# A change to a kernel

A Trainium2 kernel in Tile for eight cores. Each change is traced through the code before it is run; then its result is given, and at the end why.

## The inputs

From the reference program:

~~~python
kernel_name = 'mk_conv_preact_d2_conv_nchw256_f6e5a5'
~~~

The reference program's inputs, by name, type and shape, before any split over the cores:

~~~text
x: bfloat16 [1, 256, 96, 96]
L0_conv_Wq: bfloat16 [256, 256]
L0_conv_bq: bfloat16 [256]
L0_conv_Wk: bfloat16 [256, 256]
L0_conv_bk: bfloat16 [256]
L0_conv_Wv: bfloat16 [256, 256]
L0_conv_bv: bfloat16 [256]
L1_conv_Wc: bfloat16 [256, 256]
L1_conv_bc: bfloat16 [256]
L1_conv_Woff: bfloat16 [4, 2, 256]
L1_conv_boff: bfloat16 [4, 2]
L1_conv_Wwt: bfloat16 [4, 256]
L1_conv_bwt: bfloat16 [4]
~~~

## The kernel

This version passes the check below.

~~~python
import numpy as np
import ml_dtypes
import concourse.bass as bass
import concourse.tile as tile
from concourse import mybir
from concourse.libnrt import PhysicalAddress, logical_to_physical_core_id
from concourse.replica_groups import get_dma_mask_from_physical
BF = mybir.dt.bfloat16
F16 = mybir.dt.float16
F32 = mybir.dt.float32
U32 = mybir.dt.uint32
ALU = mybir.AluOpType
ACT = mybir.ActivationFunctionType
AX = mybir.AxisListType
POOL = mybir.EngineType.Pool
MAGIC = 12582912.0
NPIX = 9216
GN_N = 8.0 * NPIX
QOFF = 1040.0
def input_shard_spec():
    return {}
def _trig(n):
    th = 2.0 * np.pi * np.asarray(n, np.float64) / 96.0
    return np.stack([np.ones_like(th), np.cos(th), np.sin(th), np.cos(2 * th), np.sin(2 * th)], 0)
def _tables():
    bf = ml_dtypes.bfloat16
    ar = np.arange(128)
    ca = np.zeros((128, 256), bf)
    ca[:, 0:128] = np.eye(128)
    same = ar[:, None] // 32 == ar[None, :] // 32
    ca[:, 128:256] = same
    pos = np.arange(2304).reshape(18, 128)
    by, bx = _trig(pos // 96), _trig(pos % 96)
    full = (by[:, None] * bx[None, :]).reshape(25, 18, 128)
    ch = np.zeros((128, 128 + 18 * 32), np.float16)
    ch[:, 0:128] = np.eye(128)
    bas = np.zeros((128, 18, 32))
    bas[:, :, 0:25] = full.transpose(2, 1, 0)
    ch[:, 128:] = bas.reshape(128, 576)
    al = np.array([1.0, 2.0, 2.0, 1.0, 1.0])
    ys = _trig(96.0 * np.arange(7) / 7.0)
    dr = al[:, None] * ys
    di = np.zeros((5, 7))
    di[3], di[4] = -ys[4], ys[3]
    gre = dr[:, None, :, None] * dr[None, :, None, :] - di[:, None, :, None] * di[None, :, None, :]
    gim = dr[:, None, :, None] * di[None, :, None, :] + di[:, None, :, None] * dr[None, :, None, :]
    gre, gim = gre.reshape(5, 5, 49), gim.reshape(5, 5, 49)
    aq = np.zeros((32, 4, 128), np.float32)
    for q in range(4):
        ph = q * np.pi / 2
        c, s, c2 = np.round(np.cos(ph)), np.round(np.sin(ph)), np.round(np.cos(2 * ph))
        T = np.zeros((5, 5))
        T[0, 0] = 1
        T[1, 1], T[1, 2] = c, -s
        T[2, 1], T[2, 2] = s, c
        T[3, 3] = T[4, 4] = c2
        aq[0:25, q, 0:49] = np.einsum("bk,bps->kps", T, gre).reshape(25, 49) / NPIX
        aq[0:25, q, 64:113] = np.einsum("bk,bps->kps", T, gim).reshape(25, 49) / NPIX
    c2 = np.zeros((16, 128), np.float32)
    c2[ar // 8, ar] = 1
    c1 = np.zeros((128, 577), np.float32)
    c1[:, 0:128] = same
    k49 = np.arange(49)
    for a in (0, 64):
        for b in (0, 64):
            c1[a + k49, 128 + b + k49] = 1.0 / 16
    c1[:, 256:384] = ar[:, None] // 4 == ar[None, :] // 4
    c1[:, 384:512] = aq.transpose(1, 0, 2).reshape(128, 128)
    c1[ar, 512 + ar // 8] = 1
    c1[:, 528:544] = (ar[:, None] % 4 == np.arange(16)[None, :] // 4)
    c1[0:49, 544] = -QOFF
    c1[:, 545:577] = ar[:, None] == 4 * np.arange(32)[None, :]
    yy = np.arange(96)[None, :] - 96.0 * np.arange(7)[:, None] / 7.0
    d1 = (1 + 2 * sum(np.cos(2 * np.pi * k * yy / 96) for k in (1, 2, 3))) / 7.0
    dd = (d1[:, None, :, None] * d1[None, :, None, :]).reshape(49, 96, 96)
    g = np.zeros((8, 128, 1152), np.float16)
    pb = np.zeros((8, 128, 18), np.float32)
    for r in range(8):
        rows = np.concatenate([32 * b + 4 * r + np.arange(4) for b in range(3)])
        v = dd[:, rows, :].reshape(49, 3, 3, 128).transpose(0, 2, 1, 3).reshape(49, 1152)
        g[r, 0:49] = v
        g[r, 64:113] = v
        py = np.repeat(rows, 96).reshape(9, 128).T
        px = np.tile(np.arange(96), 12).reshape(9, 128).T
        pb[r] = (np.stack([px, py], -1) * (96.0 / 95.0) - 0.5).reshape(128, 18)
    return ca, ch, c1, c2, g, pb
def kernel(tc, ins, outs):
    nc = tc.nc
    out = outs[0]
    groups = [list(range(8))]
    ca_np, ch_np, c1_np, c2_np, g_np, pb_np = _tables()
    ca_d = nc.inline_tensor(ca_np, name="k_ca")
    ch_d = nc.inline_tensor(ch_np, name="k_ch")
    c1_d = nc.inline_tensor(c1_np, name="k_c1")
    c2_d = nc.inline_tensor(c2_np, name="k_c2")
    g_d = nc.inline_tensor(g_np, name="k_g")
    pb_d = nc.inline_tensor(pb_np, name="k_pb")
    t2 = nc.dram_tensor("t2", [97 * 96 * 2, 256], BF)
    pid = nc.sync.partition_id()
    ordered = {mybir.EngineType.PE, mybir.EngineType.DVE, mybir.EngineType.Activation}
    with (
        tc.sbuf_pool(name="cst", bufs=1) as cst,
        tc.sbuf_pool(name="wrk", bufs=1) as wrk,
    ):
        ca = cst.tile([128, 256], BF, name="ca")
        ident, gmb = ca[:, 0:128], ca[:, 128:256]
        nc.scalar.dma_start(out=ca[:], in_=ca_d[:])
        xs = [wrk.tile([128, 1152], BF, name="xs%d" % i) for i in range(2)]
        xsv = ins["x"].rearrange("o (r c) (q y) w -> (o r) (c q) (y w)", r=8, q=4)
        for i in range(2):
            nc.sync.dma_start(out=xs[i][:], in_=xsv[bass.ds(pid, 1), :, i * 1152:(i + 1) * 1152].rearrange("o p f -> p (o f)"))
        c1 = cst.tile([128, 577], F32, name="c1")
        nc.sync.dma_start(out=c1[:], in_=c1_d[:])
        ch = cst.tile([128, 704], F16, name="ch")
        nc.sync.dma_start(out=ch[:], in_=ch_d[:])
        gm, pairm, sameq, aq = c1[:, 0:128], c1[:, 128:256], c1[:, 256:384], c1[:, 384:512]
        gsel, maskq, qbias = c1[:, 512:528], c1[:, 528:544].rearrange("p (q m) -> p q m", q=4), c1[:, 544:545]
        sel32 = c1[:, 545:577]
        ident16, basis = ch[:, 0:128], ch[:, 128:704].rearrange("p (t m) -> p t m", t=18)
        wnat = {}
        def load_w(nme):
            w = wrk.tile([128, 2, 256], BF, name="n" + nme[-2:])
            nc.sync.dma_start(out=w[:], in_=ins[nme].rearrange("(k p) c -> p k c", p=128))
            wnat[nme] = w
        load_w("L0_conv_Wq")
        xp = wrk.tile([128, 2, 3, 384], BF, name="xp")
        xpv = ins["x"].rearrange("o (k p) (b r j) w -> p (o k) b r (j w)", p=128, b=3, r=8)
        for h in range(2):
            nc.sync.dma_start(out=xp[:, h], in_=xpv[:, h, :, bass.ds(pid, 1), :].rearrange("p b r f -> p b (r f)"))
        load_w("L0_conv_Wv")
        rows = cst.tile([1, 780], BF, name="rows")
        nc.sync.dma_start(out=rows[:, 0:256], in_=ins["L0_conv_bq"][:].unsqueeze(0))
        nc.sync.dma_start(out=rows[:, 524:780], in_=ins["L0_conv_bv"][:].unsqueeze(0))
        gt = cst.tile([128, 3, 384], F16, name="gt")
        nc.sync.dma_start(out=gt[:].rearrange("p t f -> p (t f)"), in_=g_d[bass.ds(pid, 1)].rearrange("o p f -> p (o f)"))
        load_w("L1_conv_Wc")
        c2 = cst.tile([16, 128], F32, name="c2")
        nc.sync.dma_start(out=c2[:], in_=c2_d[:])
        gselT = c2[:]
        pbt = cst.tile([128, 9, 2], F32, name="pbt")
        nc.sync.dma_start(out=pbt[:].rearrange("p a f -> p (a f)"), in_=pb_d[bass.ds(pid, 1)].rearrange("o p f -> p (o f)"))
        wfn = wrk.tile([12, 256], BF, name="wfn")
        nc.sync.dma_start(out=wfn[0:8, :], in_=ins["L1_conv_Woff"].rearrange("k o c -> (k o) c"))
        nc.sync.dma_start(out=wfn[8:12, :], in_=ins["L1_conv_Wwt"][:, :])
        nc.sync.dma_start(out=rows[:, 256:512], in_=ins["L1_conv_bc"][:].unsqueeze(0))
        nc.sync.dma_start(out=rows[:, 512:520], in_=ins["L1_conv_boff"].rearrange("k o -> (k o)").unsqueeze(0))
        nc.sync.dma_start(out=rows[:, 520:524], in_=ins["L1_conv_bwt"][:].unsqueeze(0))
        wT = {n: cst.tile([128, 2, 256], BF, name="t" + n[-2:]) for n in ("L0_conv_Wv", "L0_conv_Wq", "L1_conv_Wc")}
        wqr = cst.tile([128, 2, 3, 256], BF, name="wqr")
        bqr = cst.tile([1, 3, 256], BF, name="bqr")
        wfT = cst.tile([128, 2, 12], BF, name="wfT")
        ones = cst.tile([128, 128], BF, name="ones")
        nc.gpsimd.memset(ones[:], 1.0)
        warm = wrk.tile([128, 2], F32, name="warm")
        nc.vector.memset(warm[:], 1.0)
        zz = wrk.tile([128, 512], BF, name="zz")
        nc.vector.memset(zz[:], 0.0)
        st1 = wrk.tile([128, 2, 2], F32, name="st1")
        xT = wrk.tile([128, 3, 3, 256], BF, name="xT")
        vT = wrk.tile([128, 3, 3, 256], BF, name="vT")
        pay = wrk.tile([128, 32], F16, name="pay")
        r8 = wrk.tile([32, 8, 2], F32, name="r8")
        stat = wrk.tile([128, 2], F32, name="stat")
        wv = wrk.tile([128, 2, 256], BF, name="wv")
        nm1 = wrk.tile([128, 2], BF, name="nm1")
        bvr = wrk.tile([1, 256], BF, name="bvr")
        coef = wrk.tile([128, 8, 32], F16, name="coef")
        coefv = coef[:].rearrange("p r c -> p (r c)")
        x1 = wrk.tile([128, 2, 3, 3, 128], BF, name="x1")
        x1T0 = [wrk.tile([128, 256], BF, name="x1T0%d" % b) for b in range(3)]
        x1T = [None] + [wrk.tile([128, 3, 256], BF, name="x1T%d" % t) for t in (1, 2)]
        acc = wrk.tile([128, 2, 2, 3], F32, name="acc")
        s16 = wrk.tile([16, 4], F32, name="s16")
        r16 = wrk.tile([16, 8, 4], F32, name="r16")
        t2v = t2[:].rearrange("(e s) c -> e s c", s=2)
        with (
            tc.psum_pool(name="psX", bufs=2) as psX,
            tc.psum_pool(name="psT", bufs=2) as psT,
            tc.psum_pool(name="psS", bufs=1) as psS,
            tc.psum_pool(name="psQ", bufs=1) as psQ,
            tc.sbuf_pool(name="wA", bufs=1) as wA,
            tc.sbuf_pool(name="wB", bufs=2) as wB,
            tc.manual_schedule(engines=ordered),
        ):
            TT, TS, RED, CP = nc.vector.tensor_tensor, nc.vector.tensor_scalar, nc.vector.tensor_reduce, nc.vector.tensor_copy
            nc.scalar.activation(out=warm[:, 1:2], in_=warm[:, 0:1], func=ACT.Sqrt)
            wm = psQ.tile([128, 3, 512], F32, name="pQ")
            wmv = wm[:].rearrange("p a b -> p (a b)")
            def heat(n):
                for _ in range(n):
                    nc.tensor.matmul(wmv[:, 0:512], lhsT=zz[:, 0:128], rhs=zz[:], start=True, stop=True)
            heat(8)
            psum = psS.tile([128, 128], F32, name="sm")
            ssq = wA.tile([128, 2], F32, name="ssq")
            junk = wA.tile([128, 1152], BF, name="junk")
            junk2 = wA.tile([128, 128], F32, name="junk2")
            negm = wA.tile([128, 1], F32, name="negm")
            ext = wA.tile([128, 2, 2], F32, name="ext")
            for i in range(2):
                for n in range(9):
                    nc.tensor.matmul(psum[:], lhsT=gmb, rhs=xs[i][:, n * 128:(n + 1) * 128], start=(i + n == 0), stop=(i == 1 and n == 8))
            nc.scalar.activation(out=junk[:], in_=xs[0][:], func=ACT.Square, accum_out=ssq[:, 0:1])
            dj = wA.tile([128, 1152], BF, name="dj")
            def extreme(k, i):
                TS(dj[:], xs[i][:], 1.0 - 2.0 * k, -3.0e38, ALU.mult, ALU.max, accum_out=ext[:, k, i:i + 1])
            extreme(0, 0)
            extreme(1, 0)
            TS(junk2[:], psum[:], -1.0 / GN_N, None, ALU.mult, ALU.add, accum_out=negm[:])
            extreme(0, 1)
            extreme(1, 1)
            m4 = wA.tile([128, 4], F32, name="m4")
            mn = wA.tile([128, 4], F32, name="mn")
            m2e = wA.tile([128, 1], F32, name="m2e")
            mm = wA.tile([128, 2], F32, name="mm")
            ab = wA.tile([128, 2304], F32, name="ab")
            for i in range(4):
                nc.scalar.activation(out=ab[:, i * 576:(i + 1) * 576], in_=xs[i // 2][:, (i % 2) * 576:(i % 2 + 1) * 576], func=ACT.Abs, bias=negm[:])
            nc.scalar.activation(out=junk[:], in_=xs[1][:], func=ACT.Square, accum_out=ssq[:, 1:2])
            RED(mn[:, 0:1], ab[:, 0:576], AX.X, ALU.min, negate=True)
            RED(mm[:], ext[:], AX.X, ALU.max)
            RED(mn[:, 1:2], ab[:, 576:1152], AX.X, ALU.min, negate=True)
            TS(m4[:, 0:1], mm[:, 0:1], negm[:], None, ALU.add)
            TS(m4[:, 1:2], mm[:, 1:2], negm[:], None, ALU.subtract)
            TS(m2e[:], negm[:], negm[:], -1e-5, ALU.mult, ALU.add)
            CP(stat[:, 1:2], negm[:])
            RED(mn[:, 2:3], ab[:, 1152:1728], AX.X, ALU.min, negate=True)
            RED(m4[:, 2:3], mn[:, 0:3], AX.X, ALU.max)
            RED(m4[:, 3:4], ab[:, 1728:2304], AX.X, ALU.min, negate=True)
            heat(6)
            def wtrans(nme):
                p = psX.tile([128, 2, 256], BF, name="px")
                for ko in range(2):
                    for kc in range(2):
                        nc.tensor.transpose(p[:, kc, ko * 128:(ko + 1) * 128], wnat[nme][:, ko, kc * 128:(kc + 1) * 128], ident)
                nc.scalar.copy(wT[nme][:], p[:])
            def xtrans(t):
                px = psX.tile([128, 3, 256], BF, name="px")
                for b in range(3):
                    for h in range(2):
                        nc.tensor.transpose(px[:, b, h * 128:(h + 1) * 128], xp[:, h, b, t * 128:(t + 1) * 128], ident)
                nc.scalar.copy(xT[:, t], px[:])
            wtrans("L0_conv_Wq")
            heat(6)
            xtrans(0)
            heat(6)
            pss = psX.tile([128, 1], F32, name="px")
            for i in range(2):
                nc.tensor.matmul(pss[:], lhsT=gm, rhs=ssq[:, i:i + 1], start=(i == 0), stop=(i == 1))
            wqv = wT["L0_conv_Wq"][:].rearrange("p h (m c) -> p h m c", c=8)
            bqv = rows[:, 0:256].rearrange("p (m c) -> p m c", c=8)
            for b in range(3):
                s = (3 * b) % 8
                wd = wqr[:, :, b, :].rearrange("p h (m c) -> p h m c", c=8)
                bd = bqr[:, b, :].rearrange("p (m c) -> p m c", c=8)
                for lo_, hi_, sl in ((s, 8, 0), (0, s, 8 - s)):
                    if hi_ > lo_:
                        for h in range(2):
                            nc.gpsimd.tensor_copy(wd[:, h, :, lo_:hi_], wqv[:, h, :, sl:sl + hi_ - lo_])
                        nc.gpsimd.tensor_copy(bd[:, :, lo_:hi_], bqv[:, :, sl:sl + hi_ - lo_])
            zq = wA.tile([128, 4, 4], F32, name="zq")
            TT(zq[:], m4[:].unsqueeze(1).broadcast_to([128, 4, 4]), maskq, ALU.mult)
            pz = psS.tile([128, 16], F32, name="sm")
            nc.tensor.matmul(pz[:], lhsT=sameq, rhs=zq[:].rearrange("p q m -> p (q m)"), start=True, stop=True)
            var = wA.tile([128, 2], F32, name="var")
            sc = wA.tile([128, 5], F32, name="sc")
            TS(var[:, 0:1], pss[:], 1.0 / GN_N, m2e[:], ALU.mult, ALU.subtract)
            nc.scalar.activation(out=var[:, 1:2], in_=var[:, 0:1], func=ACT.Sqrt)
            wtrans("L0_conv_Wv")
            RED(sc[:, 0:2], pz[:].rearrange("p (q t u) -> p t q u", q=4, t=2), AX.XY, ALU.max)
            TS(sc[:, 2:3], sc[:, 0:1], sc[:, 1:2], 1.0 / 255.0, ALU.add, ALU.mult)
            nc.vector.reciprocal(sc[:, 3:4], sc[:, 2:3])
            nc.vector.reciprocal(stat[:, 0:1], var[:, 1:2])
            pst = psS.tile([32, 2], F32, name="sm")
            nc.tensor.matmul(pst[:], lhsT=sel32, rhs=stat[:], start=True, stop=True)
            heat(5)
            st32 = wA.tile([32, 2], F32, name="st32")
            TS(sc[:, 4:5], sc[:, 1:2], sc[:, 3:4], QOFF - 0.5 + 2.0 ** -12, ALU.mult, ALU.add)
            qb = wA.tile([128, 2304], F16, name="qb")
            nc.scalar.activation(out=qb[:, 1408:2304], in_=ab[:, 1408:2304], func=ACT.Identity, bias=sc[:, 4:5], scale=sc[:, 3:4])
            for lo_, hi_ in ((0, 640), (640, 1408)):
                TS(qb[:, lo_:hi_], ab[:, lo_:hi_], sc[:, 3:4], sc[:, 4:5], ALU.mult, ALU.add)
                if lo_ == 0:
                    CP(st32[:], pst[:])
            with tc.collective(replica_groups=groups, shared_outs=[r8[:]], sems=1) as cc:
                inc = cc.remote_dma_broadcast_einops(r8[:], st32[:], remote_sem=cc.sems[0], repeat="R p f -> S p R f")
                cc.wait_inc(cc.sems[0], inc, acquire=[r8[:]])
            qT = wA.tile([128, 18, 128], F16, name="qT")
            spans = ((0, 5, nc.scalar.copy, psT, "pq"), (11, 14, CP, psT, "pq"), (5, 11, nc.scalar.copy, psX, "px"), (14, 18, CP, psX, "px"))
            for i, (n0, n1, evac, pool, nm) in enumerate(spans):
                pq = pool.tile([128, 6, 128], F16, name=nm)
                for n in range(n0, n1):
                    nc.tensor.transpose(pq[:, n - n0, :], qb[:, n * 128:(n + 1) * 128], ident16)
                evac(qT[:, n0:n1, :], pq[:, 0:n1 - n0, :])
                if i == 1:
                    for j in range(4):
                        CP(st1[j * 32:(j + 1) * 32, :, :], r8[:, j::4, :])
                    CP(nm1[:], st1[:, :, 1])
            for h in range(2):
                TS(wv[:, h, :], wT["L0_conv_Wv"][:, h, :], st1[:, h, 0:1], None, ALU.mult)
            pl = psS.tile([32, 128], F32, name="sm")
            order = [n for n0, n1, _, _, _ in spans for n in range(n0, n1)]
            for n in order:
                nc.tensor.matmul(pl[:], lhsT=basis[:, n, :], rhs=qT[:, n, :], start=(n == order[0]), stop=(n == order[-1]))
            def value(t, b):
                pv = psX.tile([128, 256], F32, name="px")
                for h in range(2):
                    nc.tensor.matmul(pv[:], lhsT=xp[:, h, b, t * 128:(t + 1) * 128], rhs=wv[:, h, :], start=(h == 0), stop=False)
                nc.tensor.matmul(pv[:], lhsT=ones[0:1, :], rhs=bvr[:], start=False, stop=True)
                nc.scalar.copy(vT[:, t, b, :], pv[:])
            pQs = []
            def bias(t):
                pQ = psQ.tile([128, 3, 512], F32, name="pQ")
                for b in range(3):
                    nc.tensor.matmul(pQ[:, b, 0:256], lhsT=ones[0:1, :], rhs=bqr[:, b, :], start=True, stop=False)
                pQs.append(pQ)
            pbv = psX.tile([1, 256], F32, name="px")
            for h in range(2):
                nc.tensor.matmul(pbv[:], lhsT=nm1[:, h:h + 1], rhs=wv[:, h, :], start=(h == 0), stop=False)
            nc.tensor.matmul(pbv[:], lhsT=ones[0:1, 0:1], rhs=rows[:, 524:780], start=False, stop=True)
            nc.scalar.copy(bvr[:], pbv[:])
            ll = wA.tile([128, 32], F32, name="ll")
            for q in range(4):
                CP(ll[q * 32:(q + 1) * 32, :], pl[:, q::4])
            pc = psS.tile([128, 2, 32], F32, name="sm")
            nc.tensor.matmul(pc[:, 0, :], lhsT=aq, rhs=ll[:], start=True, stop=True)
            sq = wA.tile([128, 32], F32, name="sq")
            nc.scalar.activation(out=sq[:], in_=pc[:, 0, :], func=ACT.Square, bias=qbias)
            bias(0)
            nc.tensor.matmul(pc[:, 1, :], lhsT=pairm, rhs=sq[:], start=True, stop=True)
            CP(pay[:], pc[:, 1, :])
            TT(pay[64:128, :], pc[64:128, 1, :], pay[64:128, :], ALU.subtract)
            with tc.collective(replica_groups=groups, shared_outs=[coef[:]], sems=1) as cc:
                inc = cc.remote_dma_broadcast_einops(coef[:], pay[:], remote_sem=cc.sems[0], repeat="R p f -> S p R f")
                cc.wait_inc(cc.sems[0], inc, acquire=[coef[:]])
            value(0, 0)
            value(0, 1)
            value(0, 2)
            fqs = [wB.tile([128, 2, 3, 128], BF, name="fq%d" % t) for t in range(3)]
            def field(t, h):
                pf = psT.tile([128, 384], F32, name="pq")
                nc.tensor.matmul(pf[:], lhsT=coefv[:, h * 128:(h + 1) * 128], rhs=gt[:, t, :], start=True, stop=True)
                cl = wB.tile([128, 384], F32, name="cl")
                TS(cl[:], pf[:], 1e-30, None, ALU.max)
                nc.scalar.activation(out=fqs[t][:, h].rearrange("p b f -> p (b f)"), in_=cl[:], func=ACT.Sqrt, scale=16.0)
            def query(t, h):
                for b in range(3):
                    nc.tensor.matmul(pQs[t][:, b, 0:256], lhsT=fqs[t][:, h, b, :], rhs=wqr[:, h, b, :], start=False, stop=(h == 1))
            m0s = [wB.tile([128, 8], BF, name="m0%d" % t) for t in range(3)]
            def peak(t):
                RED(m0s[t][:], pQs[t][:, :, 0:256].rearrange("p b (m c) -> p c b m", c=8), AX.XY, ALU.max)
            def mask0():
                m1 = wB.tile([128, 16], BF, name="m1")
                tmp = wB.tile([128, 3, 32, 8], BF, name="tmp")
                def mul(b, m):
                    TT(tmp[:, b], vT[:, 0, b, :].rearrange("p (m c) -> p m c", c=8), m.unsqueeze(1).broadcast_to([128, 32, 8]), ALU.mult)
                def add(b):
                    TT(x1T0[b][:], tmp[:, b].rearrange("p m c -> p (m c)"), xT[:, 0, b], ALU.add)
                mul(0, m0s[0][:])
                CP(m1[:].rearrange("p (d c) -> p d c", d=2), m0s[0][:].unsqueeze(1).broadcast_to([128, 2, 8]))
                add(0)
                mul(1, m1[:, 3:11])
                mul(2, m1[:, 6:14])
                add(1)
                add(2)
            def mask(t):
                m1 = wB.tile([128, 16], BF, name="m1")
                TS(m1[:].rearrange("p (d c) -> p d c", d=2), m0s[t][:].unsqueeze(1).broadcast_to([128, 2, 8]), 1.0, None, ALU.add)
                tmp = wB.tile([128, 3, 32, 8], BF, name="tmp")
                for b in range(3):
                    s = (3 * b) % 8
                    TT(tmp[:, b], vT[:, t, b, :].rearrange("p (m c) -> p m c", c=8), m1[:, s:s + 8].unsqueeze(1).broadcast_to([128, 32, 8]), ALU.mult)
                TT(x1T[t][:], tmp[:].rearrange("p b m c -> p b (m c)"), xT[:, t], ALU.add)
            def backT(t):
                px = psX.tile([128, 2, 384], BF, name="px")
                for b in range(3):
                    for h in range(2):
                        nc.tensor.transpose(px[:, h, b * 128:(b + 1) * 128], (x1T0[b][:] if t == 0 else x1T[t][:, b, :])[:, h * 128:(h + 1) * 128], ident)
                return px
            def backE(t, px, hs):
                for h in hs:
                    xo = x1[:, h, t].rearrange("p b f -> p (b f)")
                    nc.scalar.activation(out=xo, in_=px[:, h, :], func=ACT.Identity, accum_out=acc[:, h, 0, t:t + 1])
                    jk = wB.tile([128, 384], BF, name="jk")
                    if t > 0:
                        nc.vector.scalar_tensor_tensor(jk[:], xo, 1.0, xo, ALU.mult, ALU.mult, accum_out=acc[:, h, 1, t:t + 1])
                    else:
                        nc.scalar.activation(out=jk[:], in_=xo, func=ACT.Square, accum_out=acc[:, h, 1, t:t + 1])
            with tc.collective(replica_groups=groups, shared_outs=[t2[:], r16[:]], sems=3) as cc:
                tot = 0
                def ship(t, slot):
                    e0 = (1 - slot) * 96
                    o = t2v[e0:e0 + 9216, slot, :].rearrange("(b r t p) c -> p r t b c", b=3, r=8, t=3)[:, :, t]
                    if t > 0:
                        return cc.remote_dma_broadcast_einops(o, x1T[t][:], remote_sem=cc.sems[0], local_sem=cc.sems[2], repeat="R p b c -> S p R b c")
                    return sum(
                        cc.remote_dma_broadcast_einops(o[:, :, b], x1T0[b][:], remote_sem=cc.sems[0], local_sem=cc.sems[2], repeat="R p c -> S p R c")
                        for b in range(3)
                    )
                field(0, 0)
                field(0, 1)
                xtrans(1)
                field(1, 0)
                TT(xT[:, 0], xT[:, 0], vT[:, 0], ALU.add)
                query(0, 0)
                query(0, 1)
                peak(0)
                mask0()
                tot += ship(0, 0)
                tot += ship(0, 1)
                field(1, 1)
                for b in range(3):
                    value(1, b)
                bias(1)
                query(1, 0)
                query(1, 1)
                xtrans(2)
                value(2, 0)
                peak(1)
                field(2, 0)
                field(2, 1)
                mask(1)
                tot += ship(1, 0)
                bias(2)
                value(2, 1)
                value(2, 2)
                query(2, 0)
                query(2, 1)
                peak(2)
                mask(2)
                p0 = backT(0)
                backE(0, p0, (0, 1))
                p1 = backT(1)
                backE(1, p1, (0, 1))
                p2 = backT(2)
                backE(2, p2, (0, 1))
                s4b = wrk.tile([128, 4], F32, name="s4b")
                RED(s4b[:], acc[:].rearrange("p h s b -> p (h s) b"), AX.X, ALU.add)
                p16 = psS.tile([16, 4], F32, name="sm")
                nc.tensor.matmul(p16[:], lhsT=gsel, rhs=s4b[:], start=True, stop=True)
                CP(s16[:], p16[:])
                inc = cc.remote_dma_broadcast_einops(r16[:], s16[:], remote_sem=cc.sems[1], repeat="R p f -> S p R f")
                cc.wait_inc(cc.sems[1], inc, acquire=[r16[:]])
                tot += ship(1, 1)
                tot += ship(2, 0)
                tot += ship(2, 1)
                wtrans("L1_conv_Wc")
                pf = psX.tile([128, 2, 12], BF, name="px")
                for kc in range(2):
                    nc.tensor.transpose(pf[:, kc, :], wfn[:, kc * 128:(kc + 1) * 128], ident[0:12, 0:12])
                nc.scalar.copy(wfT[:], pf[:])
                cc.wait_inc(cc.sems[2], 10 * nc.gpsimd.remote_dma_broadcast_local_sem_inc, acquire_for_writing=[x[:] for x in x1T0 + x1T[1:]], block_collective=True)
                cc.wait_inc(cc.sems[0], tot, acquire=[t2[:]])
        wc = wrk.tile([128, 2, 256], BF, name="wc")
        bcb = wrk.tile([128, 256], BF, name="bcb")
        W = wrk.tile([128, 9, 4, 4], F32, name="W")
        idx = wrk.tile([128, 9, 4], U32, name="idx")
        ws = wrk.tile([128, 9], F32, name="ws")
        with tc.psum_pool(name="ps5", bufs=1) as ps5:
            rs = wrk.tile([16, 4], F32, name="rs")
            nc.vector.tensor_reduce(rs[:], r16[:].rearrange("p r f -> p f r"), AX.X, ALU.add)
            pgs = ps5.tile([128, 2, 2], F32, name="pgs")
            nc.tensor.matmul(pgs[:].rearrange("p a b -> p (a b)"), lhsT=gselT, rhs=rs[:], start=True, stop=True)
            mv2 = wrk.tile([128, 2, 2], F32, name="mv2")
            nc.vector.tensor_scalar(mv2[:], pgs[:], 1.0 / GN_N, None, ALU.mult)
            va = wrk.tile([128, 2], F32, name="va")
            nc.vector.tensor_tensor(va[:], mv2[:, :, 0], mv2[:, :, 0], ALU.mult)
            nc.vector.tensor_tensor(va[:], mv2[:, :, 1], va[:], ALU.subtract)
            nc.vector.tensor_scalar(va[:], va[:], 1e-5, None, ALU.add)
            sd = wrk.tile([128, 2], F32, name="sd")
            nc.scalar.activation(out=sd[:], in_=va[:], func=ACT.Sqrt)
            rs2 = wrk.tile([128, 2], F32, name="rs2")
            nc.vector.reciprocal(rs2[:], sd[:])
            nmx = wrk.tile([128, 2, 128], BF, name="nmx")
            wf = wrk.tile([128, 2, 12], BF, name="wf")
            for h in range(2):
                nc.vector.tensor_scalar(nmx[:, h, :], ones, mv2[:, h, 0:1], -1.0, ALU.mult, ALU.mult)
                nc.vector.tensor_scalar(wf[:, h, :], wfT[:, h, :], rs2[:, h:h + 1], None, ALU.mult)
                nc.vector.tensor_scalar(wc[:, h, :], wT["L1_conv_Wc"][:, h, :], rs2[:, h:h + 1], None, ALU.mult)
            pbf = ps5.tile([128, 12], F32, name="pbf")
            for h in range(2):
                nc.tensor.matmul(pbf[:], lhsT=nmx[:, h, :], rhs=wf[:, h, :], start=(h == 0), stop=False)
            nc.tensor.matmul(pbf[:], lhsT=ones[0:1, :], rhs=rows[:, 512:524], start=False, stop=True)
            pbc = ps5.tile([128, 256], F32, name="pbc")
            for h in range(2):
                nc.tensor.matmul(pbc[:], lhsT=nmx[:, h, :], rhs=wc[:, h, :], start=(h == 0), stop=False)
            nc.tensor.matmul(pbc[:], lhsT=ones[0:1, :], rhs=rows[:, 256:512], start=False, stop=True)
            pfl = ps5.tile([128, 9, 12], F32, name="pfl")
            for t in range(9):
                for h in range(2):
                    nc.tensor.matmul(pfl[:, t, :], lhsT=x1[:, h, t % 3, t // 3, :], rhs=wf[:, h, :], start=(h == 0), stop=(h == 1))
            nc.scalar.copy(bcb[:], pbc[:])
            bfs = wrk.tile([128, 12], F32, name="bfs")
            nc.vector.tensor_copy(bfs[:], pbf[:])
            fl = wrk.tile([128, 9, 12], F32, name="fl")
            nc.vector.tensor_tensor(fl[:], pfl[:], bfs[:].unsqueeze(1).broadcast_to([128, 9, 12]), ALU.add)
            ii = wrk.tile([128, 9, 4, 2], F32, name="ii")
            nc.vector.tensor_scalar(ii[:], fl[:, :, 0:8].rearrange("p t (k o) -> p t k o", o=2), 96.0 / 95.0, None, ALU.mult)
            nc.vector.tensor_tensor(ii[:], ii[:], pbt[:].unsqueeze(2).broadcast_to([128, 9, 4, 2]), ALU.add)
            lo = wrk.tile([128, 72], F32, name="lo")
            iif = ii[:].rearrange("p t k o -> p (t k o)")
            nc.vector.tensor_scalar(lo[:], iif, 0.0, 94.0, ALU.max, ALU.min)
            nc.vector.tensor_scalar(lo[:], lo[:], -0.5, MAGIC, ALU.add, ALU.add)
            nc.vector.tensor_scalar(lo[:], lo[:], -MAGIC, None, ALU.add)
            dd = wrk.tile([128, 72, 2], F32, name="dd")
            nc.vector.tensor_tensor(dd[:, :, 0], iif, lo[:], ALU.subtract)
            nc.vector.tensor_scalar(dd[:, :, 1], dd[:, :, 0], -1.0, None, ALU.add)
            hat = wrk.tile([128, 72, 2], F32, name="hat")
            nc.vector.scalar_tensor_tensor(dd[:], dd[:], -1.0, dd[:], ALU.mult, ALU.min)
            nc.vector.tensor_scalar(hat[:], dd[:], 1.0, 0.0, ALU.add, ALU.max)
            lov = lo[:].rearrange("p (n o) -> p n o", o=2)
            idf = wrk.tile([128, 36], F32, name="idf")
            nc.vector.tensor_scalar(idf[:], lov[:, :, 1], 96.0, 96.0, ALU.mult, ALU.add)
            nc.vector.tensor_tensor(idx[:].rearrange("p t k -> p (t k)"), idf[:], lov[:, :, 0], ALU.add)
            lg = fl[:, :, 8:12]
            mx = wrk.tile([128, 9], F32, name="mx")
            nc.vector.tensor_reduce(mx[:], lg, AX.X, ALU.max)
            ex = wrk.tile([128, 9, 4], F32, name="ex")
            nc.vector.tensor_tensor(ex[:], lg, mx[:].unsqueeze(2).broadcast_to([128, 9, 4]), ALU.subtract)
            nc.scalar.activation(out=ex[:], in_=ex[:], func=ACT.Exp)
            nc.vector.tensor_reduce(mx[:], ex[:], AX.X, ALU.add)
            nc.vector.reciprocal(mx[:], mx[:])
            nc.vector.tensor_tensor(ex[:], ex[:], mx[:].unsqueeze(2).broadcast_to([128, 9, 4]), ALU.mult)
            hv = hat[:].rearrange("p (n o) s -> p n o s", o=2)
            wy = wrk.tile([128, 36, 2], F32, name="wy")
            nc.vector.tensor_tensor(wy[:], hv[:, :, 1, :], ex[:].rearrange("p t k -> p (t k)").unsqueeze(2).broadcast_to([128, 36, 2]), ALU.mult)
            Wv = W[:].rearrange("p t k (xs ys) -> p (t k) xs ys", ys=2)
            for xsl in range(2):
                nc.vector.tensor_tensor(Wv[:, :, xsl, :], wy[:], hv[:, :, 0, xsl:xsl + 1].broadcast_to([128, 36, 2]), ALU.mult)
            nc.vector.tensor_reduce(ws[:], W[:].rearrange("p t k j -> p t (k j)"), AX.X, ALU.add)
        t2g = t2[:].rearrange("(e s) c -> e (s c)", s=2)
        pieces = [(0, 0, 3, 5), (1, 0, 3, 8), (2, 0, 2, 9), (2, 2, 1, 9)]
        ob = [wrk.tile([128, 2, p[2] * 128], BF, name="ob%d" % i) for i, p in enumerate(pieces)]
        orx = [wrk.tile([128, 8, 2, p[2] * 128], BF, name="or%d" % i) for i, p in enumerate(pieces)]
        outv = out.rearrange("o (h p) (b r j) w -> b (o h) p r (j w)", p=128, b=3, r=8)
        with (
            tc.sbuf_pool(name="gp", bufs=6) as gp,
            tc.sbuf_pool(name="w6", bufs=3) as w6,
            tc.psum_pool(name="ps6", bufs=2) as ps6,
            tc.psum_pool(name="ps7", bufs=2) as ps7,
            tc.collective(replica_groups=groups, shared_outs=[o[:] for o in orx], sems=4) as cc,
        ):
            gts = {}
            def gather(n):
                gts[n] = gp.tile([128, 4, 1024], BF, name="gth")
                for k in range(4):
                    nc.gpsimd.indirect_dma_start(out=gts[n][:, k, :], out_offset=None, in_=t2g, in_offset=bass.IndirectOffsetOnAxis(ap=idx[:, n, k:k + 1], axis=0))
            def combine(n):
                b, t = n // 3, n % 3
                dg = w6.tile([128, 17, 128], BF, name="dg")
                for k in range(4):
                    for j in range(4):
                        nc.vector.tensor_scalar(dg[:, k * 4 + j, :], ident, W[:, n, k, j:j + 1], None, ALU.mult)
                nc.vector.tensor_scalar(dg[:, 16, :], ident, ws[:, n:n + 1], None, ALU.mult)
                pG = [ps6.tile([128, 128], F32, name="pG%d" % h) for h in range(2)]
                for i in range(16):
                    k, j = i // 4, i % 4
                    for h in range(2):
                        nc.tensor.matmul(pG[h][:], lhsT=gts[n][:, k, j * 256 + h * 128:j * 256 + (h + 1) * 128], rhs=dg[:, i, :], start=(i == 0), stop=(i == 15))
                gs = w6.tile([128, 2, 128], BF, name="gs")
                for h in range(2):
                    nc.scalar.copy(gs[:, h, :], pG[h][:])
                po = ps7.tile([128, 2, 128], F32, name="po")
                for ho in range(2):
                    nc.tensor.matmul(po[:, ho, :], lhsT=bcb[:, ho * 128:(ho + 1) * 128], rhs=dg[:, 16, :], start=True, stop=False)
                    for h in range(2):
                        nc.tensor.matmul(po[:, ho, :], lhsT=wc[:, h, ho * 128:(ho + 1) * 128], rhs=gs[:, h, :], start=False, stop=(h == 1))
                i, p = next((i, p) for i, p in enumerate(pieces) if p[0] == b and p[1] <= t < p[1] + p[2])
                nc.vector.tensor_tensor(ob[i][:, :, (t - p[1]) * 128:(t - p[1] + 1) * 128], po[:], x1[:, :, t, b, :], ALU.add)
            def deliver(i):
                b, t0, nt, _ = pieces[i]
                for arm in tc.SwitchCoreId([POOL], n=512):
                    r = arm.logical % 8
                    base = arm.logical - r
                    def route(a, d):
                        sp = logical_to_physical_core_id(base + a, arm.node_id_4)
                        dp = logical_to_physical_core_id(base + d, arm.node_id_4)
                        return PhysicalAddress.from_phys(dp, node_id=arm.node_id_4), get_dma_mask_from_physical(sp, dp)
                    if r == 0:
                        cc.wait_entry_barrier(synchronizes=[orx[i][:]])
                        cc.wait_inc(cc.sems[i], sum(route(a, 0)[1].bit_count() for a in range(1, 8)), acquire=[orx[i][:]])
                    else:
                        pa, mask = route(r, 0)
                        cc.remote_dma(
                            orx[i][:, r].rearrange("p h f -> p (h f)"),
                            ob[i][:].rearrange("p h f -> p (h f)"),
                            remote_sem=cc.sems[i], pid=pa.pnc, routing_id=pa.rid, dma_engine_mask=mask,
                        )
                with tc.If(pid < 1):
                    for h in range(2):
                        f = slice(t0 * 128, (t0 + nt) * 128)
                        nc.sync.dma_start(out=outv[b, h][:, 0, f], in_=ob[i][:, h, :])
                        nc.sync.dma_start(out=outv[b, h][:, 1:8, f], in_=orx[i][:, 1:8, h, :])
            for n in range(9):
                gather(n)
                combine(n)
                for i, p in enumerate(pieces):
                    if p[3] == n + 1:
                        deliver(i)
~~~

## The check

Each version is built for the chip and then run in the instruction-level simulator with its race detector on. The run must end, and the outputs must be finite and agree with the reference within bounds. A version can fail by a data race, a semaphore race, a deadlock, NaN or inf, wrong values, a read of memory that it has not written, or a refusal by the build. The simulator fills memory that was never written with NaN and refuses most reads of bytes that still belong to an earlier tile. Tile gives a tile its slot at its first write; tiles of one tag take their slots in the order in which the code first writes them, while other ready work may be reordered; a deadlock over slots is found when the kernel is built.

## Change 1, to the kernel above

~~~diff
--- before.py
+++ after.py
@@ -74,7 +74,8 @@
     d1 = (1 + 2 * sum(np.cos(2 * np.pi * k * yy / 96) for k in (1, 2, 3))) / 7.0
     dd = (d1[:, None, :, None] * d1[None, :, None, :]).reshape(49, 96, 96)
     g = np.zeros((8, 128, 1152), np.float16)
-    pb = np.zeros((8, 128, 18), np.float32)
+    pb = np.ones((8, 128, 26), np.float32)
+    pb[0, :, 18:26] = np.array([1, 0, 0, 0, 0, 0, 0, 0])
     for r in range(8):
         rows = np.concatenate([32 * b + 4 * r + np.arange(4) for b in range(3)])
         v = dd[:, rows, :].reshape(49, 3, 3, 128).transpose(0, 2, 1, 3).reshape(49, 1152)
@@ -82,7 +83,7 @@
         g[r, 64:113] = v
         py = np.repeat(rows, 96).reshape(9, 128).T
         px = np.tile(np.arange(96), 12).reshape(9, 128).T
-        pb[r] = (np.stack([px, py], -1) * (96.0 / 95.0) - 0.5).reshape(128, 18)
+        pb[r, :, 0:18] = (np.stack([px, py], -1) * (96.0 / 95.0) - 0.5).reshape(128, 18)
     return ca, ch, c1, c2, g, pb
 def kernel(tc, ins, outs):
     nc = tc.nc
@@ -97,6 +98,7 @@
     pb_d = nc.inline_tensor(pb_np, name="k_pb")
     t2 = nc.dram_tensor("t2", [97 * 96 * 2, 256], BF)
     pid = nc.sync.partition_id()
+    pidg = nc.gpsimd.partition_id()
     ordered = {mybir.EngineType.PE, mybir.EngineType.DVE, mybir.EngineType.Activation}
     with (
         tc.sbuf_pool(name="cst", bufs=1) as cst,
@@ -137,8 +139,8 @@
         c2 = cst.tile([16, 128], F32, name="c2")
         nc.sync.dma_start(out=c2[:], in_=c2_d[:])
         gselT = c2[:]
-        pbt = cst.tile([128, 9, 2], F32, name="pbt")
-        nc.sync.dma_start(out=pbt[:].rearrange("p a f -> p (a f)"), in_=pb_d[bass.ds(pid, 1)].rearrange("o p f -> p (o f)"))
+        pbt = cst.tile([128, 26], F32, name="pbt")
+        nc.sync.dma_start(out=pbt[:], in_=pb_d[bass.ds(pid, 1)].rearrange("o p f -> p (o f)"))
         wfn = wrk.tile([12, 256], BF, name="wfn")
         nc.sync.dma_start(out=wfn[0:8, :], in_=ins["L1_conv_Woff"].rearrange("k o c -> (k o) c"))
         nc.sync.dma_start(out=wfn[8:12, :], in_=ins["L1_conv_Wwt"][:, :])
@@ -173,6 +175,12 @@
         s16 = wrk.tile([16, 4], F32, name="s16")
         r16 = wrk.tile([16, 8, 4], F32, name="r16")
         t2v = t2[:].rearrange("(e s) c -> e s c", s=2)
+        pk = wrk.tile([128, 8, 5], F32, name="pk")
+        rk = wrk.tile([128, 8, 5], F32, name="rk")
+        er = wrk.tile([128, 8, 2, 128], BF, name="er")
+        eb = wrk.tile([128, 2, 128], BF, name="eb")
+        nc.gpsimd.memset(pk[:], 0.0)
+        nc.gpsimd.memset(er[:], 0.0)
         with (
             tc.psum_pool(name="psX", bufs=2) as psX,
             tc.psum_pool(name="psT", bufs=2) as psT,
@@ -398,33 +406,33 @@
                     )
                 field(0, 0)
                 field(0, 1)
-                xtrans(1)
+                TT(xT[:, 0], xT[:, 0], vT[:, 0], ALU.add)
                 field(1, 0)
-                TT(xT[:, 0], xT[:, 0], vT[:, 0], ALU.add)
+                field(1, 1)
                 query(0, 0)
                 query(0, 1)
                 peak(0)
                 mask0()
                 tot += ship(0, 0)
                 tot += ship(0, 1)
-                field(1, 1)
+                xtrans(1)
                 for b in range(3):
                     value(1, b)
+                field(2, 0)
+                field(2, 1)
                 bias(1)
                 query(1, 0)
                 query(1, 1)
+                peak(1)
+                mask(1)
+                tot += ship(1, 0)
                 xtrans(2)
                 value(2, 0)
-                peak(1)
-                field(2, 0)
-                field(2, 1)
-                mask(1)
-                tot += ship(1, 0)
                 bias(2)
+                query(2, 0)
+                query(2, 1)
                 value(2, 1)
                 value(2, 2)
-                query(2, 0)
-                query(2, 1)
                 peak(2)
                 mask(2)
                 p0 = backT(0)
@@ -495,7 +503,7 @@
             nc.vector.tensor_tensor(fl[:], pfl[:], bfs[:].unsqueeze(1).broadcast_to([128, 9, 12]), ALU.add)
             ii = wrk.tile([128, 9, 4, 2], F32, name="ii")
             nc.vector.tensor_scalar(ii[:], fl[:, :, 0:8].rearrange("p t (k o) -> p t k o", o=2), 96.0 / 95.0, None, ALU.mult)
-            nc.vector.tensor_tensor(ii[:], ii[:], pbt[:].unsqueeze(2).broadcast_to([128, 9, 4, 2]), ALU.add)
+            nc.vector.tensor_tensor(ii[:], ii[:], pbt[:, 0:18].rearrange("p (a f) -> p a f", f=2).unsqueeze(2).broadcast_to([128, 9, 4, 2]), ALU.add)
             lo = wrk.tile([128, 72], F32, name="lo")
             iif = ii[:].rearrange("p t k o -> p (t k o)")
             nc.vector.tensor_scalar(lo[:], iif, 0.0, 94.0, ALU.max, ALU.min)
@@ -526,6 +534,14 @@
             Wv = W[:].rearrange("p t k (xs ys) -> p (t k) xs ys", ys=2)
             for xsl in range(2):
                 nc.vector.tensor_tensor(Wv[:, :, xsl, :], wy[:], hv[:, :, 0, xsl:xsl + 1].broadcast_to([128, 36, 2]), ALU.mult)
+            pku = pk[:].bitcast(U32)
+            nc.vector.tensor_copy(pk[:, 1:5, 0:4], W[:, 8])
+            nc.vector.tensor_copy(pk[:, 5:8, 0:4], W[:, 7, 1:4])
+            nc.vector.tensor_copy(pku[:, 0:1, 4], idx[:, 8, 0:1])
+            nc.vector.tensor_copy(pku[:, 1:5, 4], idx[:, 8])
+            nc.vector.tensor_copy(pku[:, 5:8, 4], idx[:, 7, 1:4])
+            um = pbt[:, 18:26].rearrange("p (t k) -> p t k", t=2).unsqueeze(3).broadcast_to([128, 2, 4, 4])
+            nc.vector.tensor_tensor(W[:, 7:9], W[:, 7:9], um, ALU.mult)
             nc.vector.tensor_reduce(ws[:], W[:].rearrange("p t k j -> p t (k j)"), AX.X, ALU.add)
         t2g = t2[:].rearrange("(e s) c -> e (s c)", s=2)
         pieces = [(0, 0, 3, 5), (1, 0, 3, 8), (2, 0, 2, 9), (2, 2, 1, 9)]
@@ -537,25 +553,33 @@
             tc.sbuf_pool(name="w6", bufs=3) as w6,
             tc.psum_pool(name="ps6", bufs=2) as ps6,
             tc.psum_pool(name="ps7", bufs=2) as ps7,
-            tc.collective(replica_groups=groups, shared_outs=[o[:] for o in orx], sems=4) as cc,
+            tc.collective(replica_groups=groups, shared_outs=[o[:] for o in orx] + [rk[:], er[:]], sems=6) as cc,
         ):
             gts = {}
+            def fetch(n, k, ap):
+                nc.gpsimd.indirect_dma_start(out=gts[n][:, k, :], out_offset=None, in_=t2g, in_offset=bass.IndirectOffsetOnAxis(ap=ap, axis=0))
             def gather(n):
                 gts[n] = gp.tile([128, 4, 1024], BF, name="gth")
-                for k in range(4):
-                    nc.gpsimd.indirect_dma_start(out=gts[n][:, k, :], out_offset=None, in_=t2g, in_offset=bass.IndirectOffsetOnAxis(ap=idx[:, n, k:k + 1], axis=0))
-            def combine(n):
-                b, t = n // 3, n % 3
+                kept = {7: 1, 8: 0}.get(n, 4)
+                for k in range(kept):
+                    fetch(n, k, idx[:, n, k:k + 1])
+                if kept < 4:
+                    with tc.If(pidg > 0) as donated:
+                        for k in range(kept, 4):
+                            fetch(n, k, idx[:, n, k:k + 1])
+                    with donated.Else():
+                        nc.gpsimd.memset(gts[n][:, kept:4, :], 0.0)
+            def feats(n, heads, wcol, wsum):
+                nd = 4 * heads
                 dg = w6.tile([128, 17, 128], BF, name="dg")
-                for k in range(4):
-                    for j in range(4):
-                        nc.vector.tensor_scalar(dg[:, k * 4 + j, :], ident, W[:, n, k, j:j + 1], None, ALU.mult)
-                nc.vector.tensor_scalar(dg[:, 16, :], ident, ws[:, n:n + 1], None, ALU.mult)
+                for i in range(nd):
+                    nc.vector.tensor_scalar(dg[:, i, :], ident, wcol(i), None, ALU.mult)
+                nc.vector.tensor_scalar(dg[:, 16, :], ident, wsum, None, ALU.mult)
                 pG = [ps6.tile([128, 128], F32, name="pG%d" % h) for h in range(2)]
-                for i in range(16):
+                for i in range(nd):
                     k, j = i // 4, i % 4
                     for h in range(2):
-                        nc.tensor.matmul(pG[h][:], lhsT=gts[n][:, k, j * 256 + h * 128:j * 256 + (h + 1) * 128], rhs=dg[:, i, :], start=(i == 0), stop=(i == 15))
+                        nc.tensor.matmul(pG[h][:], lhsT=gts[n][:, k, j * 256 + h * 128:j * 256 + (h + 1) * 128], rhs=dg[:, i, :], start=(i == 0), stop=(i == nd - 1))
                 gs = w6.tile([128, 2, 128], BF, name="gs")
                 for h in range(2):
                     nc.scalar.copy(gs[:, h, :], pG[h][:])
@@ -564,10 +588,22 @@
                     nc.tensor.matmul(po[:, ho, :], lhsT=bcb[:, ho * 128:(ho + 1) * 128], rhs=dg[:, 16, :], start=True, stop=False)
                     for h in range(2):
                         nc.tensor.matmul(po[:, ho, :], lhsT=wc[:, h, ho * 128:(ho + 1) * 128], rhs=gs[:, h, :], start=False, stop=(h == 1))
+                return po
+            res = {}
+            def combine(n):
+                b, t = n // 3, n % 3
+                po = feats(n, 4, lambda i: W[:, n, i // 4, i % 4:i % 4 + 1], ws[:, n:n + 1])
                 i, p = next((i, p) for i, p in enumerate(pieces) if p[0] == b and p[1] <= t < p[1] + p[2])
-                nc.vector.tensor_tensor(ob[i][:, :, (t - p[1]) * 128:(t - p[1] + 1) * 128], po[:], x1[:, :, t, b, :], ALU.add)
-            def deliver(i):
-                b, t0, nt, _ = pieces[i]
+                nc.vector.tensor_tensor(ob[i][:, :, (t - p[1]) * 128:(t - p[1] + 1) * 128], po[:], res.get(n, x1[:, :, t, b, :]), ALU.add)
+            def extra():
+                cc.wait_inc(cc.sems[4], inc, acquire=[rk[:]])
+                gts["e"] = gp.tile([128, 4, 1024], BF, name="gth")
+                fetch("e", 0, rk[:].bitcast(U32)[:, 0, 4:5])
+                wse = wrk.tile([128, 1], F32, name="wse")
+                nc.vector.tensor_reduce(wse[:], rk[:, 0, 0:4], AX.X, ALU.add)
+                po = feats("e", 1, lambda i: rk[:, 0, i:i + 1], wse[:])
+                nc.scalar.copy(eb[:], po[:])
+            def to_core0(recv, sendap, sem):
                 for arm in tc.SwitchCoreId([POOL], n=512):
                     r = arm.logical % 8
                     base = arm.logical - r
@@ -576,23 +612,40 @@
                         dp = logical_to_physical_core_id(base + d, arm.node_id_4)
                         return PhysicalAddress.from_phys(dp, node_id=arm.node_id_4), get_dma_mask_from_physical(sp, dp)
                     if r == 0:
-                        cc.wait_entry_barrier(synchronizes=[orx[i][:]])
-                        cc.wait_inc(cc.sems[i], sum(route(a, 0)[1].bit_count() for a in range(1, 8)), acquire=[orx[i][:]])
+                        cc.wait_entry_barrier(synchronizes=[recv])
+                        cc.wait_inc(sem, sum(route(a, 0)[1].bit_count() for a in range(1, 8)), acquire=[recv])
                     else:
                         pa, mask = route(r, 0)
                         cc.remote_dma(
-                            orx[i][:, r].rearrange("p h f -> p (h f)"),
-                            ob[i][:].rearrange("p h f -> p (h f)"),
-                            remote_sem=cc.sems[i], pid=pa.pnc, routing_id=pa.rid, dma_engine_mask=mask,
+                            recv[:, r].rearrange("p h f -> p (h f)"), sendap.rearrange("p h f -> p (h f)"),
+                            remote_sem=sem, pid=pa.pnc, routing_id=pa.rid, dma_engine_mask=mask,
                         )
+            def residual():
+                xr = wrk.tile([128, 2, 2, 128], F32, name="xr")
+                for i, rs_ in ((0, (5, 6, 7)), (1, (1, 2, 3, 4))):
+                    src = x1[:, :, 1 + i, 2, :]
+                    for r in rs_:
+                        nc.vector.tensor_tensor(xr[:, i], src, er[:, r], ALU.add)
+                        src = xr[:, i]
+                    res[7 + i] = xr[:, i]
+            def deliver(i):
+                b, t0, nt, _ = pieces[i]
+                to_core0(orx[i][:], ob[i][:], cc.sems[i])
                 with tc.If(pid < 1):
                     for h in range(2):
                         f = slice(t0 * 128, (t0 + nt) * 128)
                         nc.sync.dma_start(out=outv[b, h][:, 0, f], in_=ob[i][:, h, :])
                         nc.sync.dma_start(out=outv[b, h][:, 1:8, f], in_=orx[i][:, 1:8, h, :])
+            inc = cc.remote_dma_broadcast_einops(rk[:], pk[:], remote_sem=cc.sems[4], rearrange="R P S F -> S P R F")
             for n in range(9):
                 gather(n)
                 combine(n)
+                if n == 1:
+                    extra()
+                if n == 4:
+                    to_core0(er[:], eb[:], cc.sems[5])
+                if n == 5:
+                    residual()
                 for i, p in enumerate(pieces):
                     if p[3] == n + 1:
                         deliver(i)
~~~

### Trace

1. Hunks in order.
- `pb` grows from 18 to 26 columns, filled with ones; core 0's columns 18:26 become 1,0,0,0,0,0,0,0. The position values still go to `pb[r, :, 0:18]`.
- `pidg` is a partition id on gpsimd. `pbt` becomes [128, 26].
- New tiles in `wrk`: `pk`, `rk` [128,8,5] F32, `er` [128,8,2,128] BF, `eb` [128,2,128] BF. `pk` and `er` are memset on gpsimd.
- The field/xtrans/value/bias/query order changes under `manual_schedule`.
- `ii` reads `pbt[:, 0:18]`. `pk` is filled from `W` and `idx`, and then `W[:, 7:9]` is multiplied by `um`.
- The last collective gets `rk` and `er` as shared outs and six semaphores. The new helpers are `fetch`, `feats`, `extra`, `to_core0` and `residual`; `gather` has an If/Else for n = 7 and 8.

2. Does the reorder make a cycle between the ordered queues? PE now runs f00, f01, f10, f11, q00, q01, xt1, v10..v12, f20, f21, bias1, q10, q11, xt2, v20, bias2, q20, q21, v21, v22. DVE runs cl00, cl01, TT, cl10, cl11, peak0, mask0, cl20, cl21, peak1, mask1, peak2, mask2. ACT runs sqrt00, sqrt01, sqrt10, sqrt11, copy xt1, three value copies, sqrt20, sqrt21, copy xt2, v20, v21, v22.
- `pq` has two slots: f10 needs cl00, f11 needs cl01, f20 needs cl10, f21 needs cl11. Each of these precedes any DVE instruction that depends on the waiting matmul.
- `cl` has two slots: cl10 needs sqrt00, cl11 needs sqrt01, cl20 needs sqrt10. None of those sqrts waits on a later DVE item.

3. `pQ` has one slot. bias1 needs peak0, which needs q01, earlier on PE. bias2 needs peak1; DVE reaches peak1 after cl20 and cl21, whose matmuls precede bias1 on PE. peak1 needs q11, which is before bias2. The chain is acyclic.
- `px` has two slots, each evacuated by the next ACT copy. ACT's copy of xt1 stands behind sqrt11, which needs cl11 and hence f11, earlier on PE.
- v10 to v12 wait only on those copies. xt2's copy stands behind sqrt21, which needs cl21; cl21 follows mask0, which needs only q01 and the tile 0 data.

4. Are the inputs of the moved reads present? `TT(xT[:, 0], xT[:, 0], vT[:, 0], ALU.add)` follows `value(0, 0..2)` and `xtrans(0)`, and precedes `mask0`. `mask(1)` needs xT 1 and vT 1, written by `xtrans(1)` and `value(1, b)` before it. `mask(2)` needs v21 and v22, issued before it. The ships still number 6 + 2 + 2 = 10, matching `10 * nc.gpsimd.remote_dma_broadcast_local_sem_inc`.

5. Mask and packing. `um` is [128, 2, 4, 4]. On core 0 tile 7 keeps head 0 and tile 8 keeps none; on the others everything is 1. The `pk` copies read `W[:, 8]` ([128,4,4] into `pk[:, 1:5, 0:4]`) and `W[:, 7, 1:4]` ([128,3,4] into rows 5:8) before the in-place multiply, in DVE code order on tracked tiles. `ws` is reduced after the multiply, so core 0 has ws[7] from head 0 only and ws[8] = 0.

6. Could the integer index be damaged? The copies are U32 to U32 through the Vector engine, which the Trainium skill describes as fp32 internally and exact below 2^24. The largest index is 96 + 94·96 + 94 = 9214, so the value is exact. From there the bits move by DMA only, and `rk[:].bitcast(U32)[:, 0, 4:5]` restores them. As fp32 those bits would be a subnormal, but no arithmetic reads column 4: the weights are `rk[:, 0, 0:4]`.

7. Which block arrives where? "R P S F -> S P R F" sends `pk[:, S]` of rank R to `rk[:, R]` on rank S, so `rk[:, 0]` on core r is core 0's row r. Cores 1–4 get tile 8 heads 0–3 and cores 5–7 get tile 7 heads 1–3. Core 0 gets row 0, whose weights are zero from the memset and whose index is valid. `rk` is read only after `cc.wait_inc(cc.sems[4], inc, acquire=[rk[:]])`; `inc` is assigned before the loop calls `extra`. The builder's handling of `rearrange=` is not printed.

8. The donated result. `feats("e", 1, ...)` uses dg 0..3 and 16, start at i = 0 and stop at i = 3, and reads only `gts["e"][:, 0, :]`, all of which `fetch` writes. The bias term is bcb times the sum of the four weights. `t2` was broadcast to all cores and `bcb`/`wc` come from the all-core statistics, so any core can do the job. Core 0's tile 7 has one head's bias and the donors supply the rest; the sum is complete.

9. Residual. Tile 7 adds er rows 5, 6, 7 and tile 8 adds rows 1 to 4, matching step 7. `x1[:, :, 1 + i, 2, :]` with i = 0 is t = 1, b = 2, that is n = 7. On cores 1–7 `er` stays at its memset zero, so the residual is plain x1. `residual()` runs at n = 5, before combine(7). Rounding the parts to bf16 costs about the output's own rounding.

10. Is stale or NaN data multiplied by zero weights on core 0? For n = 7, k = 0 is fetched and the Else memsets 1:4; for n = 8 the Else memsets 0:4. All sixteen blocks are written in either arm, so 0 × finite holds.

11. Slots of `gth`: first-write order is 0, 1, e, 2, 3, 4, 5, 6, 7, 8 with six slots. Tile 4 reuses tile 0's, 5 reuses 1's, 6 reuses e's, 7 reuses 2's and 8 reuses 3's; each earlier tile is combined before the later gather. Tile 8's first write is inside the If on gpsimd, where both arms write it and only gpsimd has work. No combine needs a later gather.

12. Semaphores and core-to-core waits. sems 0–3 serve pieces, 4 serves `rk` and 5 serves `er`, so no wait is met by another transfer. The broadcast is issued before any core's wait on sems[4] and depends on no gather. Core 0's wait on sems[5] needs the seven donors' `eb`, which depend on their own `extra` only. Core 0 therefore waits on nothing that waits on core 0.

13. Can a donor write `er` on core 0 before its memset? `er` is among `shared_outs`, and the memset stands far before the collective. `pk` and `eb` are not rewritten after sending, so their outgoing reads have no later writer to meet.

14. Space and operands. New persistent bytes are 160 + 160 + 4096 + 512 + 2048 + a few, about 7 KiB, far from filling the partition beside gp (48 KiB), orx (36 KiB) and the small tiles. PSUM in the last phase remains 4 + 2 banks. gpsimd touches no PSUM.

15. Weighing: no fault stands. The riskiest new access is the DVE read of `er`, remotely written on core 0 and only memset elsewhere; `cc.wait_inc(sem, ..., acquire=[recv])` closes it on core 0 and the initial memset on the others. The remaining doubt is the builder's treatment of the If/Else gathers and `rearrange=`. The version is expected to pass.

Verdict before the run: it passes the check (chance of passing: 78 in 100).

### Result

The version passed the check.

## Why change 1 passed

A near version produced NaN or inf:

~~~text
concourse.bass_interp.WorkerFailure: Worker process crashed during simulation: 1 (exit code 1)
Worker 1 raised bass_rust.NonfiniteError: t2 has 65536 nan elements, 50% of the runs that the gather moves
~~~

From that version to this one:

~~~diff
--- before.py
+++ after.py
@@ -538,4 +538,5 @@
             nc.vector.tensor_copy(pk[:, 1:5, 0:4], W[:, 8])
             nc.vector.tensor_copy(pk[:, 5:8, 0:4], W[:, 7, 1:4])
+            nc.vector.tensor_copy(pku[:, 0:1, 4], idx[:, 8, 0:1])
             nc.vector.tensor_copy(pku[:, 1:5, 4], idx[:, 8])
             nc.vector.tensor_copy(pku[:, 5:8, 4], idx[:, 7, 1:4])
@@ -564,7 +565,9 @@
                     fetch(n, k, idx[:, n, k:k + 1])
                 if kept < 4:
-                    with tc.If(pidg > 0):
+                    with tc.If(pidg > 0) as donated:
                         for k in range(kept, 4):
                             fetch(n, k, idx[:, n, k:k + 1])
+                    with donated.Else():
+                        nc.gpsimd.memset(gts[n][:, kept:4, :], 0.0)
             def feats(n, heads, wcol, wsum):
                 nd = 4 * heads
~~~

The tightest place is the helper gather on core 0. `rk[:, 0]` there is core 0's own `pk` row 0: its weights stay at the memset zero, but `fetch("e", 0, ...)` still moves data by its index. The line `nc.vector.tensor_copy(pku[:, 0:1, 4], idx[:, 8, 0:1])` supplies a valid one.

Without it the index is 0. `ship` writes slot 0 only from `e0 = (1 - slot) * 96`, so from row 96 up; slot 1 starts at row 0. Each index of a gather moves 1024 elements: rows e and e+1, two 256-wide slots each. At index 0 both slot-0 parts are unwritten: 128 × 512 = 65536 NaN out of 128 × 1024, exactly "65536 nan elements, 50%". The other hunk, the `Else`, writes only `gts` in SBUF, so it cannot mend a fault in `t2`. The cause is thereby pinned; only core 0 uses row 0, though how "Worker 1" is numbered is not printed.

Computed indices run from 96 to 9214; slot 0 reaches row 9311 and slot 1 row 9215, so both rows are written. The deciding rule, from the message and the check, is that a gather may not move unwritten DRAM, zero weight or not. On a chip those bytes would be whatever lay there, and zero times a NaN pattern stays NaN (not run).

The trace in hindsight. Step 7 decided it: row 0 has zero weights and an index that "is valid", though it does not say why 0 would be invalid. Step 11 is false: "Tile 4 reuses tile 0's". The first six writers are 0, 1, e, 2, 3, 4, so 5 reuses 0's slot, 6 reuses 1's, 7 reuses e's and 8 reuses 2's; still safe. Step 12 is false: donors' `eb` "depend on their own `extra` only", and core 0 "waits on nothing that waits on core 0". `extra` reads `rk`, whose count takes in the broadcasts of all eight cores, core 0's included, and core 0's reads of `er` need that `eb`; there is no cycle, since no broadcast of `pk` needs an `eb`. Steps 7 and 15 left `rearrange=` open; the pass settles it in the simulator.

To carry over. When a core is given dummy work with zero weights, check that its gather index still lands on rows that every writer has covered; a memset index of 0 can point at unwritten padding.
